# Transformer block: differential attention, feed-forward, gated convolution, mixture of experts

A Trainium2 kernel in raw Bass, and a series of changes to it. Each change is traced through the code, then its result is given.

The kernel runs in stages: `prepare` loads and conditions weights, then `project`, `attend`, `merge_and_ffn`, `convolve` and `experts` work on groups of tokens, heads or sequences, with unrolled turns. Across the stages the sync engine moves tiles between HBM and SBUF, the tensor engine transposes and multiplies into PSUM, the scalar engine applies functions and copies, the vector engine normalises and combines, and the Pool engine computes powers and masks. Order comes from counted semaphores: a producer raises one on completion, and a consumer waits for a count computed from the turn and the step. `Chain` does the same for results that an engine reads back itself. Two-slot buffers and shared PSUM banks are reused only after a count shows that their last reader has finished.

## The inputs

The reference program's inputs, by name, type and shape:

~~~text
L0_attn_x: float32 [8, 1024, 256]
L0_attn_Wq1: float32 [256, 256]
L0_attn_Wq2: float32 [256, 256]
L0_attn_Wk1: float32 [256, 256]
L0_attn_Wk2: float32 [256, 256]
L0_attn_Wv: float32 [256, 512]
L0_attn_Wo: float32 [512, 256]
L0_attn_lq1: float32 [16, 16]
L0_attn_lk1: float32 [16, 16]
L0_attn_lq2: float32 [16, 16]
L0_attn_lk2: float32 [16, 16]
L0_ffn_W1: float32 [1024, 256]
L0_ffn_b1: float32 [1024]
L0_ffn_W2: float32 [256, 1024]
L0_ffn_b2: float32 [256]
L1_attn_W1: float32 [256, 512]
L1_attn_b1: float32 [512]
L1_attn_W2: float32 [256, 256]
L1_attn_b2: float32 [256]
L1_attn_conv_shared_weight: float32 [16, 15]
L1_ffn_gate_w: float32 [16, 256]
L1_ffn_gate_b: float32 [16]
L1_ffn_We1: float32 [16, 256, 128]
L1_ffn_be1: float32 [16, 128]
L1_ffn_We2: float32 [16, 128, 256]
L1_ffn_be2: float32 [16, 256]
L1_ffn_We3: float32 [16, 256, 128]
L1_ffn_be3: float32 [16, 128]
L1_ffn_ws1: float32 [256, 256]
L1_ffn_bs1: float32 [256]
L1_ffn_ws2: float32 [256, 256]
L1_ffn_bs2: float32 [256]
L1_ffn_ws3: float32 [256, 256]
L1_ffn_bs3: float32 [256]
~~~

## The kernel

This version passes the check below. Parts that the changes do not touch are left out, as marked.

~~~python
import math
from contextlib import ExitStack
import concourse.bass as bass
from concourse import mybir
F32, BF16 = mybir.dt.float32, mybir.dt.bfloat16
ALU, ACT, AX = mybir.AluOpType, mybir.ActivationFunctionType, mybir.AxisListType
P = 128
B, S, E = 8, 1024, 256
H, D = 16, 16
VD = 2 * D
VC = VD + 1
EC = E // P
GT = 4
GN = GT * P
G = B * S // GN
GB = S // GN
SB = S // P
MATS = 4
FF = 4 * E
FM = FF // P
K = 15
PAD = K // 2
NE, NG, INTER, NSH = 16, 4, 128, 2
NX = NE + NSH
EPG = NE // NG
EPS = 1e-5
LAM_INIT = 0.8 - 0.6 * math.exp(-0.3 * (12 - 1))
MASKED = -1e30
BIG = 1e30
class Chain:
    def __init__(self, eng, sem, per_turn=0):
        self.eng, self.sem, self.per, self.base, self.n = eng, sem, per_turn, 0, 0
    def turn(self, g):
        assert self.n in (0, self.per), (self.n, self.per)
        self.base, self.n = g * self.per, 0
    def mark(self, ins):
        ins.then_inc(self.sem, 1)
        self.n += 1
    def wait(self):
        self.eng.wait_ge(self.sem, self.base + self.n)
    def link(self, ins):
        self.mark(ins)
        self.wait()
def at(ap, g):
    one = ap[g:g + 1] if isinstance(g, int) else ap[bass.ds(g, 1)]
    names = [f"d{n}" for n in range(len(ap.shape) - 1)]
    return one.rearrange(f"a {' '.join(names)} -> (a {names[0]}) {' '.join(names[1:])}")
def turns(eng, n, unroll, body):
    for r in range(unroll):
        body(r, 0, r, unroll)
# ... lines 51 to 53 left out
    i = n // unroll - 1
    for r in range(unroll):
        body(i * unroll + r, i, r, unroll - 1 - r)
def wait_pos(eng, sem, value):
    if not isinstance(value, int) or value > 0:
        eng.wait_ge(sem, value)
def wait_apart(eng, go, sem, value):
    if isinstance(value, int):
        eng.wait_ge(sem, value)
        return
    with eng.register() as count:
        eng.reg_mov(count, value)
        eng.wait_ge(go, 1)
        eng.wait_ge(sem, count)
class Mem:
    def __init__(self, nc, ctx, tag):
        self.nc, self.ctx, self.tag = nc, ctx, tag
    def sb(self, name, shape, dt=F32):
        return self.ctx.enter_context(self.nc.sbuf_tensor(f"{self.tag}_{name}", shape, dt))
    def ps(self, name, shape=(P, 512)):
        return self.ctx.enter_context(self.nc.psum_tensor(f"{self.tag}_{name}", list(shape), F32))
    def sem(self, name):
        return self.nc.semaphore(f"{self.tag}_{name}").__enter__()
    def sems(self, name, n):
        return [self.sem(f"{name}{i}") for i in range(n)]
def mean_var(v, chain, go, src, stats, mv, tiles):
    for t in range(tiles):
        chain.mark(v.bn_stats(stats[:, t, :], src(t)))
    wait_apart(v, go, chain.sem, chain.base + chain.n)
    for t in range(tiles):
        chain.mark(v.bn_aggr(mv[:, t, :], stats[:, t, :]))
    chain.wait()
def bcast(ap, shape):
    return ap.to_broadcast(shape)
def prepare(nc, m, I, C):
    with ExitStack() as ctx:
# ... lines 90 to 104 left out
        def _(sp):
# ... lines 106 to 109 left out
            for h in range(H):
                r = h * D % P
                sp.dma_start(C["filt"][r:r + D, h * D // P, :],
                             I["cw"][h, :].partition_broadcast(D)).then_inc(small, 16)
            for n, name in enumerate(("lq1", "lk1", "lq2", "lk2")):
                sp.dma_start(lqk[:, n, :], I[name].rearrange("h d -> (h d)").partition_broadcast(P)).then_inc(small, 16)
            n0 = 0
            for name in ("xw1", "xw3"):
                we, ws = {"xw1": ("We1", "ws1"), "xw3": ("We3", "ws3")}[name]
                for c in range(EC):
                    sp.dma_start(C[name][:, c, 0:NE], I[we].rearrange("e (c p) n -> c p e n", p=P)[c]).then_inc(C["s_moe"], 16)
                    sp.dma_start(C[name][:, c, NE:NX], I[ws].rearrange("(c p) (x n) -> c p x n", p=P, x=NSH)[c]).then_inc(C["s_moe"], 16)
                    n0 += 2
            sp.dma_start(C["xw2"][:, 0:NE], I["We2"].rearrange("e p n -> p e n")).then_inc(C["s_moe"], 16)
            sp.dma_start(C["xw2"][:, NE:NX], I["ws2"].rearrange("(x p) n -> p x n", p=P)).then_inc(C["s_moe"], 16)
            sp.dma_start(C["xb1"][:], I["xb1"]).then_inc(C["s_moe"], 16)
            sp.dma_start(C["xb3"][:], I["xb3"]).then_inc(C["s_moe"], 16)
            sp.dma_start(C["xb2"][:], I["be2"]).then_inc(C["s_moe"], 16)
            sp.dma_start(C["bs2"][:], I["bs2"].partition_broadcast(P)).then_inc(C["s_moe"], 16)
            sp.dma_start(C["gw"][:], I["gw"].rearrange("(c p) e -> p c e", p=P)).then_inc(C["s_moe"], 16)
# ... lines 130 to 161 left out
        def _(pe):
            pe.wait_ge(vec, 3)
            nc.tensor.matmul(psum[:, 0:2], ones[:], part[:], start=True, stop=True).then_inc(tot, 1)
        @block.scalar
        def _(act):
# ... lines 167 to 171 left out
        def _(v):
            ch = Chain(v, vec)
            v.sem_inc(C["go"], 1)
            ch.mark(v.memset(ones[:], 1.0))
            v.wait_ge(wload, 32)
            w = [C["w1t"][:].rearrange("p c n -> p (c n)"), C["w2t"][:].rearrange("p c n -> p (c n)")]
            for n in range(2):
                ch.mark(v.tensor_reduce(part[:, n:n + 1], w[n], AX.X, ALU.add, apply_absolute_value=True))
            assert ch.n == 3
            v.wait_ge(small, 16 * (H + 4))
            for n in range(2):
                ch.link(v.tensor_tensor(lqk[:, 2 * n, :], lqk[:, 2 * n, :], lqk[:, 2 * n + 1, :], ALU.mult))
                ch.mark(v.tensor_reduce(lsum[:, n, :], lqk[:, 2 * n, :].rearrange("p (h d) -> p h d", h=H), AX.X, ALU.add))
            ch.link(v.tensor_reduce(fmax[:], C["filt"][:], AX.X, ALU.max))
            assert ch.n == 8
            v.tensor_tensor(C["filt"][:], C["filt"][:], bcast(fmax[:].unsqueeze(2), [P, EC, K]), ALU.subtract).then_inc(vec, 1)
# ... lines 188 to 205 left out
def project(nc, I, C, x_in, parts, values):
    with ExitStack() as ctx:
# ... lines 208 to 223 left out
        NQ = MATS * EC
# ... lines 225 to 229 left out
        def _(sp):
            for g in range(2):
                sp.dma_start(x[:, g], at(xg, g)).then_inc(x_loaded[g], 16)
            def body(g, i, r, left):
                if left >= 2:
                    sp.wait_ge(xn_ready, g + 1)
                    sp.dma_start(x[:, r], at(xg, g + 2)).then_inc(x_loaded[r], 16)
                for n in range(NQ):
                    sp.wait_ge(parts_ready, g * NQ + n + 1)
                    sp.dma_start(part_dst(i, r, n), pt[:, n % 4]).then_inc(part_stored[n % 4], 16)
                sp.wait_ge(v_copied, g * GT + GT + 2)
                sp.dma_start(value_dst(i, r), vs[:, r].rearrange("p h t v -> p h (t v)")).then_inc(v_stored[r], 16)
            def part_dst(i, r, n):
                m0, c0 = n // EC, n % EC
# ... lines 244 to 248 left out
            for n in range(4):
                sp.wait_ge(part_stored[n], 16 * (G * NQ // 4 + 1))
            for r in range(2):
                sp.wait_ge(v_stored[r], 16 * (G // 2 + 1))
        @block.gpsimd
        def _(pool):
            pool.memset(vs[:, :, :, :, VD:VC].rearrange("p s h t o -> p (s h t) o"), 1.0).then_inc(ones_set, 1)
            def rstd_of(g):
                pool.wait_ge(var_ready, g + 1)
                nc.gpsimd.tensor_tensor(rstd[:], var[:], C["neghalf"][:, 0:GT], ALU.pow).then_inc(rstd_ready, 1)
            rstd_of(0)
            turns(pool, G, 2, lambda g, i, r, left: rstd_of(g + 1) if left else None)
        @block.vector
# ... lines 262 to 265 left out
            def pre(g, r):
                st.turn(g)
                v.wait_ge(x_loaded[r], pre_load(g))
                mean_var(v, st, C["go"], lambda t: x[:, r, t], stats, mv, GT)
                v.tensor_scalar(var[:], mv[:, :, 1], EPS, None, ALU.add).then_inc(var_ready, 1)
                v.wait_ge(rstd_ready, g + 1)
                for t in range(GT):
                    ins = v.tensor_scalar(xn[:, t], x[:, r, t], mv[:, t, 0:1], rstd[:, t:t + 1], ALU.subtract, ALU.mult)
                ins.then_inc(xn_ready, 1)
# ... lines 275 to 277 left out
            def body(g, i, r, left):
                sp_.turn(g)
                for n in range(NQ):
                    if n == 4 and left:
                        loads["n"] = 16 * (i + 1 + r)
                        pre(g + 1, (r + 1) % 2)
                    v.wait_ge(hi_ready, g * NQ + n + 1)
                    v.tensor_tensor(rest[:, n % 2], qk[n % 4][:], pt[:, n % 4, 0], ALU.subtract).then_inc(qk_split, 1)
                    v.wait_ge(qk_split, g * NQ + n + 1 + 4)
                    sp_.link(v.tensor_copy(pt[:, n % 4, 1], rest[:, n % 2]))
                    v.tensor_tensor(pt[:, n % 4, 2], rest[:, n % 2], pt[:, n % 4, 1], ALU.subtract).then_inc(parts_ready, 1)
# ... lines 289 to 292 left out
        def _(act):
# ... lines 294 to 297 left out
            act.sem_inc(v_copied, 2)
            act.wait_ge(ones_set, 1)
            def xt_copy(g, r):
                for c in range(EC):
                    act.wait_ge(tp_ready, g * EC + c + 1)
                    act.activation(xt[:, r, c], tp[c][:], ACT.Copy).then_inc(xt_ready, 1)
            def body(g, i, r, left):
                for n in range(NQ):
                    act.wait_ge(qk_ready, g * NQ + n + 1)
                    act.wait_ge(part_stored[n % 4], 16 * (g * (NQ // 4) + n // 4 + 1))
                    act.activation(pt[:, n % 4, 0], qk[n % 4][:], ACT.Copy).then_inc(hi_ready, 1)
                if left:
                    xt_copy(g + 1, (r + 1) % 2)
                act.wait_ge(v_stored[r], 16 * (i + 1))
                for t in range(GT):
                    act.wait_ge(v_ready, g * GT + t + 1)
                    act.activation(vs[:, r, :, t, 0:VD], vp[t % 2][:].rearrange("p (h v) -> p h v", h=H),
                                   ACT.Copy).then_inc(v_copied, 1)
# ... lines 316 to 326 left out
            def body(g, i, r, left):
                pe.wait_ge(xt_ready, (g + 1) * EC)
                for n in range(NQ):
                    pe.wait_ge(qk_split, g * NQ + n + 1)
                    for c in range(EC):
                        ins = nc.tensor.matmul(qk[n % 4][:], C["wqk"][:, n // EC, c, n % EC * P:(n % EC + 1) * P],
                                               xt[:, r, c], start=(c == 0), stop=(c == EC - 1))
                    ins.then_inc(qk_ready, 1)
                if left:
                    transposes(g + 1)
                for t in range(GT):
                    pe.wait_ge(v_copied, g * GT + t + 1)
                    for c in range(EC):
                        ins = nc.tensor.matmul(vp[t % 2][:], xt[:, r, c, t * P:(t + 1) * P], C["wv"][:, c],
                                               start=(c == 0), stop=(c == EC - 1))
                    ins.then_inc(v_ready, 1)
            transposes(0)
            turns(pe, G, 2, body)
def attend(nc, I, C, parts, values, heads):
    PAIRS = [(0, 0), (0, 1), (1, 0), (1, 1), (0, 2), (2, 0)]
    KR = len(PAIRS) * D
    SL = 4
    T = B * H
    HB = GN // P
    SCALE = 1.0 / math.sqrt(D)
    MB = 64
    OW = MB + VC
    ST = [(half, j, mp, max(0, j - HB * half) * P) for half in (1, 0) for j in range(HB * (half + 1)) for mp in range(2)]
    NST = len(ST)
    at_st = {(half, j): n for n, (half, j, mp, off) in enumerate(ST) if mp}
    NSEL = 2 * 2 * HB
    ITEMS = [(mp, i) for mp in range(2) for k in range(HB) for i in (HB + k, k)]
    NI = len(ITEMS)
    ITEM_AT = [0, 2, 4, 6, 8, 10, 12, 14, 16, 18, 19, 20, 21, 22, 23, 23]
    LAG = 5
# ... lines 362 to 364 left out
    with ExitStack() as ctx:
# ... lines 366 to 387 left out
        LOADS = 16 * (2 * len(PAIRS) + 1)
        PLACED = 16 * 3
# ... lines 390 to 406 left out
            def body(t, i, r, left):
                if left >= 1:
                    place(t + 1, (r + 1) % SL)
                if left >= 3:
                    wait_pos(sp, pv_done[0], t)
                    load(t + 3, (r + 3) % SL)
                if not isinstance(t, int) or t:
                    store(t - 1, (r - 1) % 2)
# ... lines 415 to 423 left out
        def _(pe):
# ... lines 425 to 437 left out
            def scores(t, s, n):
                half, j, mp, off = ST[n]
                wait_pos(pe, exp_done, t * NST + n - 1)
                nc.tensor.matmul(stp[n % 2][:, off:GN], ops[:, s, 2 + mp, j * P:(j + 1) * P],
                                 ops[:, s, mp, half * GN + off:(half + 1) * GN], start=True, stop=True).then_inc(st_ready, 1)
            def pv(t, s, half, j):
                last = HB * (half + 1) - 1
                if j == 0:
                    wait_pos(pe, o_copied[half], t)
                pe.wait_ge(exp_done, t * NST + at_st[half, j] + 1)
                off = max(0, j - HB * half) * P
                if j >= HB * half:
# ... lines 450 to 463 left out
            def body(t, i, r, left):
# ... lines 465 to 467 left out
                if left >= 2:
                    pe.wait_ge(loaded[s2], LOADS * (i + 1 + (r >= 2)))
                for n in range(NST):
                    scores(t, s, n)
# ... lines 472 to 501 left out
        def _(act):
# ... lines 503 to 506 left out
            def body(t, i, r, left):
                for n, (half, j, mp, off) in enumerate(ST):
                    if j == 0 and mp == 0:
                        wait_pos(act, pv_done[half], t)
                    act.wait_ge(st_ready, t * NST + n + 1)
                    act.activation(pr[half][:, mp, j, off:GN], stp[n % 2][:, off:GN], ACT.Exp, scale=SCALE).then_inc(exp_done, 1)
                    if n == COPY0_AT and not (isinstance(t, int) and t == 0):
                        copy_o(t - 1, 0)
                copy_o(t, 1)
# ... lines 516 to 518 left out
        @block.gpsimd
        def _(pool):
            pool.memset(ops[KR:KR + 3, :, :, :].rearrange("p s m n -> p (s m n)"), 1.0).then_inc(ones_set, 1)
            def body(t, i, r, left):
                for n, (half, j, mp, off) in enumerate(ST):
                    if j >= HB * half:
                        wait_apart(pool, ones_set, exp_done, t * NST + n + 1)
                        d = pr[half][:, mp, j, off:off + P]
                        pool.affine_select(out=d, in_=d, compare_op=ALU.is_ge, fill=0.0, base=0,
                                           pattern=[[1, P]], channel_multiplier=-1).then_inc(masked, 1)
            turns(pool, T, SL, body)
        @block.vector
        def _(v):
# ... lines 532 to 540 left out
            def max_parts(t, s, uses):
                mc.turn(t)
                v.wait_ge(mt_ready, t + 1)
                v.tensor_scalar(mneg[:, 0], tp[0:2 * SB, 0:P], -1.0, None, ALU.mult).then_inc(mt_read, 1)
                v.wait_ge(mt_read, t + 1)
                if not isinstance(uses, int) or uses:
# ... lines 547 to 551 left out
            def norm(t, q, uses, half):
# ... lines 553 to 559 left out
                nch.link(v.tensor_scalar(rl[:, :, 1], rl[:, :, 1], lam, None, ALU.mult))
                v.tensor_tensor(o12[:, 1], o[:, :, MB:MB + VD], bcast(rl[:, :, 1:2], [P, HB, VD]), ALU.mult).then_inc(ot_read, 1)
                v.wait_ge(ot_read, k + 1)
                wait_pos(v, o_stored[q], 16 * uses)
                v.tensor_tensor(ofin[:, q, half * HB:(half + 1) * HB], o12[:, 0], o12[:, 1], ALU.add).then_inc(head_ready, 1)
            def body(t, i, r, left):
                if left >= 1:
                    max_parts(t + 1, r, i + 1)
                for n in range(NI):
                    if left >= 2:
                        reduce_item(t + 2, n)
                    if n in NORM_AT and not (isinstance(t, int) and t == 0):
                        norm(t - 1, (r - 1) % 2, 2 * i + (r - 1) // 2, NORM_AT[n])
            NORM_AT = {1: 1, 6: 0}
# ... lines 574 to 590 left out
def merge_and_ffn(nc, I, C, heads, x_in, x_out):
    HC = H * VD // P
    with ExitStack() as ctx:
# ... lines 594 to 614 left out
        NTP = HC + EC
# ... lines 616 to 621 left out
            def body(g, i, r, left):
                sp.wait_ge(x1_ready, g + 1)
                if left >= 2:
                    load(g + 2, i + 1, r)
                sp.wait_ge(out_ready, g + 1)
                sp.dma_start(at(og, g), xo[:, r]).then_inc(x_stored[r], 16)
# ... lines 628 to 638 left out
            def body(g, i, r, left):
                if left:
                    serve_a(3 + 4 * g)
                power.serve(nc, pool, var[:], rstd[:], 3 + 4 * g + (3 if left else 0))
# ... lines 643 to 645 left out
        def _(pe):
            pe.wait_ge(C["s_ffn"], 48)
            def transposed(src, n):
                pass
            def merge(g, base):
                pe.wait_ge(on_ready, g + 1)
                for c in range(HC):
                    wait_pos(pe, tp_copied, base + c - 1)
                    for t in range(GT):
                        ins = nc.tensor.transpose(tp[c % 2][:, t * P:(t + 1) * P], on[:, t, c * P:(c + 1) * P], C["ident"][:])
                    ins.then_inc(tp_ready, 1)
                for t in range(GT):
                    pe.wait_ge(tp_copied, base + HC)
                    if t % 2 == 0:
                        wait_pos(pe, ya_read, g)
# ... lines 661 to 663 left out
                    ins.then_inc(ya_ready, 1)
            def turn_x(g, base):
                pe.wait_ge(xn_ready, g + 1)
                for c in range(EC):
                    pe.wait_ge(tp_copied, base + HC + c - 1)
                    for t in range(GT):
                        ins = nc.tensor.transpose(tp[c % 2][:, t * P:(t + 1) * P], xn[:, t, c * P:(c + 1) * P], C["ident"][:])
                    ins.then_inc(tp_ready, 1)
            def body(g, i, r, left):
                pe.wait_ge(tp_copied, (g + 1) * NTP)
                for n in range(FM):
                    pe.wait_ge(gelu_done, g * FM + n + 1)
                    for c in range(EC):
                        ins = nc.tensor.matmul(hp[n % 2][:], C["w1t"][:, c, n * P:(n + 1) * P], xt[:, c], start=(c == 0), stop=(c == EC - 1))
                    ins.then_inc(hid_ready, 1)
                if left:
                    merge(g + 1, (g + 1) * NTP)
                pe.wait_ge(gelu_done, (g + 1) * FM + 2)
                for t in range(GT):
                    if t % 2 == 0:
                        wait_pos(pe, yo_read, 2 * g - 1 + t // 2)
                    for n in range(FM):
                        ins = nc.tensor.matmul(yo[t // 2][:, t % 2 * E:(t % 2 + 1) * E], ht[:, n, t * P:(t + 1) * P],
                                               C["w2t"][:, n], start=(n == 0), stop=(n == FM - 1))
                    ins.then_inc(yo_ready, 1)
                if left:
                    turn_x(g + 1, (g + 1) * NTP)
# ... lines 691 to 694 left out
        def _(act):
            act.sem_inc(gelu_done, 2)
            def group(g, base):
                act.wait_ge(centred, g + 1)
                act.activation(sq[:], xc[:], ACT.Square).then_inc(squared, 1)
                for c in range(HC):
                    act.wait_ge(tp_ready, base + c + 1)
                    act.activation(mt[:, c], tp[c % 2][:], ACT.Copy).then_inc(tp_copied, 1)
            def x_group(base):
                for c in range(EC):
                    act.wait_ge(tp_ready, base + HC + c + 1)
                    act.activation(xt[:, c], tp[c % 2][:], ACT.Copy).then_inc(tp_copied, 1)
            def body(g, i, r, left):
                for n in range(FM):
                    act.wait_ge(hid_ready, g * FM + n + 1)
                    act.activation(ht[:, n], hp[n % 2][:], ACT.Gelu, bias=C["b1"][:, n:n + 1]).then_inc(gelu_done, 1)
                    if n == FM // 2 and left:
                        act.wait_ge(centred, g + 2)
                        act.activation(sq[:], xc[:], ACT.Square).then_inc(squared, 1)
                if left:
                    for c in range(HC):
                        act.wait_ge(tp_ready, (g + 1) * NTP + c + 1)
                        act.activation(mt[:, c], tp[c % 2][:], ACT.Copy).then_inc(tp_copied, 1)
                    x_group((g + 1) * NTP)
            group(0, 0)
            x_group(0)
            turns(act, G, 2, body)
        @block.vector
        def _(v):
            for r in range(2):
                v.sem_inc(x_stored[r], 16)
            hch, ach, bch, cch = Chain(v, hc, 4), Chain(v, s1, 3 * GT - 1), Chain(v, s2, 2 * GT), Chain(v, s3, 2 * GT + GT)
            def head_norm(g, r, uses, k):
                hch.turn(g)
                v.wait_ge(h_loaded[r], 16 * uses)
                src = os_[:, r].rearrange("p h t v -> p (h t) v")
                shape = [P, H * GT, VD]
                hch.link(v.tensor_reduce(hm[:], src, AX.X, ALU.add))
# ... lines 733 to 738 left out
                dst = on[:].rearrange("p t (h v) -> p h t v", h=H)
                hrv = hr[:].rearrange("p (h t) -> p h t", h=H)
                for t in range(GT):
                    ins = v.tensor_tensor(dst[:, :, t], xc[:].rearrange("p (h t) v -> p h t v", h=H)[:, :, t],
                                          bcast(hrv[:, :, t:t + 1], [P, H, VD]), ALU.mult)
                ins.then_inc(on_ready, 1)
            def merged(g, r, uses, k):
                ach.turn(g)
                bch.turn(g)
                v.wait_ge(ya_ready, (g + 1) * GT)
                y = lambda t: ya[t // 2][:, t % 2 * E:(t % 2 + 1) * E]
                mean_var(v, ach, C["go"], y, stats, mv, GT)
                power.ask(v, v.tensor_scalar(var[:], mv[:, :, 1], EPS, None, ALU.add), k)
                for t in range(GT):
                    ins = v.tensor_scalar(yn[:, t], y(t), mv[:, t, 0:1], rstd[:, t:t + 1], ALU.subtract, ALU.mult)
                    if t == GT - 1:
                        ins.then_inc(ya_read, 1)
                    else:
                        ach.mark(ins)
                v.wait_ge(ya_read, g + 1)
                v.wait_ge(x_loaded[r], 16 * uses)
                v.tensor_tensor(x1[:, r], xs[:, r], yn[:], ALU.add).then_inc(x1_ready, 1)
                v.wait_ge(x1_ready, g + 1)
                mean_var(v, bch, C["go"], lambda t: x1[:, r, t], stats, mv, GT)
                power.ask(v, v.tensor_scalar(var[:], mv[:, :, 1], EPS, None, ALU.add), k + 1)
                for t in range(GT):
                    ins = v.tensor_scalar(xn[:, t], x1[:, r, t], mv[:, t, 0:1], rstd[:, t:t + 1], ALU.subtract, ALU.mult)
                ins.then_inc(xn_ready, 1)
            def finish(g, i, r, k):
# ... lines 768 to 778 left out
                v.wait_ge(x_stored[r], 16 * (i + 1))
                cch.wait()
                v.tensor_tensor(xo[:, r], x1[:, r], yb[:], ALU.add).then_inc(out_ready, 1)
            def body(g, i, r, left):
                if left:
                    head_norm(g + 1, (r + 1) % 2, i + 1 + r, 3 + 4 * g)
                    merged(g + 1, (r + 1) % 2, i + 1 + r, 3 + 4 * g + 1)
                finish(g, i, r, 3 + 4 * g + (3 if left else 0))
# ... lines 787 to 789 left out
def convolve(nc, I, C, x_in, x_out):
    NT = 5
    TILES = [(c, h) for c in range(EC) for h in range(GB)]
    NTL = len(TILES)
    with ExitStack() as ctx:
# ... lines 795 to 816 left out
            def body(b, i, r, left):
                sp.wait_ge(out_ready, b + 1)
                sp.dma_start(at(og, b), xo[:, r]).then_inc(x_stored[r], 16)
                if left >= 2:
                    sp.dma_start(xs[:, r], at(xg, b + 2)).then_inc(x_loaded[r], 16)
# ... lines 822 to 827 left out
        def _(pool):
            def body(b, i, r, left):
                if left:
                    power.serve(nc, pool, var[:], rstd[:], 1 + 2 * b)
                power.serve(nc, pool, var[:], rstd[:], 1 + 2 * b + (1 if left else 0))
            power.serve(nc, pool, var[:], rstd[:], 0)
            turns(pool, B, 2, body)
        @block.tensor
        def _(pe):
            pe.wait_ge(C["s_conv"], 64)
            pe.wait_ge(edges, 2 + EC * NT)
            def gates(b):
                pe.wait_ge(xn_ready, b + 1)
                for n, (c, h) in enumerate(TILES):
                    wait_pos(pe, tp_copied, b * NTL + n - 1)
                    for t in range(GT):
                        ins = nc.tensor.transpose(tp[n % 2][:, t * P:(t + 1) * P], xn[:, h * GT + t, c * P:(c + 1) * P], C["ident"][:])
                    ins.then_inc(tp_ready, 1)
                pe.wait_ge(tp_copied, (b + 1) * NTL)
                for n, (c, h) in enumerate(TILES):
                    for dst, ready, read, col in ((gpp, g_ready, sig_done, E), (ap, a_ready, glu_done, 0)):
                        wait_pos(pe, read, b * NTL + n)
                        for k in range(EC):
                            ins = nc.tensor.matmul(dst[:], C["cw1"][:, k, col + c * P:col + (c + 1) * P],
                                                   xt[:, k, h * GN:(h + 1) * GN], start=(k == 0), stop=(k == EC - 1))
                        ins.then_inc(ready, 1)
            def body(b, i, r, left):
                pe.wait_ge(glu_done, (b + 1) * NTL)
                for n, (c, h) in enumerate(TILES):
                    wait_pos(pe, taps_read, b * NTL + n - 1)
                    for k in range(NT):
                        ins = nc.tensor.matmul(tap[n % 2][:], dg[:, c, k], gp[:, c, h * GN + k:(h + 1) * GN + k],
                                               start=(k == 0), stop=(k == NT - 1))
                    ins.then_inc(taps_ready, 1)
                if left:
                    gates(b + 1)
                pe.wait_ge(acc_ready, (b + 1) * NTL)
                for t in range(SB):
                    if t % 2 == 0:
                        wait_pos(pe, yo_read, b * (SB // 2) + t // 2 - 1)
                    for c in range(EC):
                        ins = nc.tensor.matmul(yo[t // 2 % 2][:, t % 2 * E:(t % 2 + 1) * E], acc[:, c, t * P:(t + 1) * P],
                                               C["cw2"][:, c], start=(c == 0), stop=(c == EC - 1))
                    ins.then_inc(yo_ready, 1)
# ... lines 872 to 874 left out
        def _(act):
            def gates(b):
                for n, (c, h) in enumerate(TILES):
                    act.wait_ge(tp_ready, b * NTL + n + 1)
                    act.activation(xt[:, c, h * GN:(h + 1) * GN], tp[n % 2][:], ACT.Copy).then_inc(tp_copied, 1)
                wait_pos(act, glu_done, b * NTL)
                for n, (c, h) in enumerate(TILES):
                    act.wait_ge(g_ready, b * NTL + n + 1)
                    act.activation(sg[:, c, h * GN:(h + 1) * GN], gpp[:], ACT.Sigmoid, bias=C["cb1"][:, EC + c:EC + c + 1])\
                        .then_inc(sig_done, 1)
# ... lines 885 to 887 left out
        def _(v):
# ... lines 889 to 891 left out
            v.memset(gp[:, :, 0:PAD], 0.0).then_inc(edges, 1)
            v.memset(gp[:, :, PAD + S:], 0.0).then_inc(edges, 1)
            for c in range(EC):
                for k in range(NT):
                    v.tensor_scalar(dg[:, c, k], C["ident"][:], C["filt"][:, c, k:k + 1], None, ALU.mult).then_inc(edges, 1)
            v.wait_ge(edges, 2 + EC * NT)
            pch, tch, ych = Chain(v, s1, 2 * SB), Chain(v, s2, (K - NT - 2) * NTL), Chain(v, s3, 3 * SB)
            def pre(b, r, uses, k):
                pch.turn(b)
                v.wait_ge(x_loaded[r], 16 * uses)
                mean_var(v, pch, C["go"], lambda t: xs[:, r, t], stats, mv, SB)
                power.ask(v, v.tensor_scalar(var[:], mv[:, :, 1], EPS, None, ALU.add), k)
                for t in range(SB):
                    ins = v.tensor_scalar(xn[:, t], xs[:, r, t], mv[:, t, 0:1], rstd[:, t:t + 1], ALU.subtract, ALU.mult)
                ins.then_inc(xn_ready, 1)
            def glu(b):
                wait_pos(v, acc_ready, b * NTL)
                for n, (c, h) in enumerate(TILES):
                    v.wait_ge(a_ready, b * NTL + n + 1)
                    v.wait_ge(sig_done, b * NTL + n + 1)
                    v.scalar_tensor_tensor(out=gp[:, c, PAD + h * GN:PAD + (h + 1) * GN], in0=ap[:], scalar=C["cb1"][:, c:c + 1],
                                           in1=sg[:, c, h * GN:(h + 1) * GN], op0=ALU.add, op1=ALU.mult).then_inc(glu_done, 1)
            def body(b, i, r, left):
                if left:
                    pre(b + 1, (r + 1) % 2, i + 1 + r, 1 + 2 * b)
                tch.turn(b)
                v.wait_ge(glu_done, (b + 1) * NTL)
                for k in range(NT, K):
                    for n, (c, h) in enumerate(TILES):
                        a = acc[:, c, h * GN:(h + 1) * GN]
                        if k == NT:
                            v.wait_ge(taps_ready, b * NTL + n + 1)
                        elif k == NT + 1:
                            v.wait_ge(taps_read, b * NTL + n + 1)
                        else:
                            v.wait_ge(s2, tch.base + (k - NT - 2) * NTL + n + 1)
                        ins = v.scalar_tensor_tensor(out=a, in0=gp[:, c, h * GN + k:(h + 1) * GN + k],
                                                     scalar=C["filt"][:, c, k:k + 1], in1=tap[n % 2][:] if k == NT else a,
                                                     op0=ALU.mult, op1=ALU.add)
                        if k == NT:
                            ins.then_inc(taps_read, 1)
                        elif k == K - 1:
                            ins.then_inc(acc_ready, 1)
                        else:
                            tch.mark(ins)
                if left:
                    glu(b + 1)
                ych.turn(b)
                wait_pos(v, out_ready, b)
                for n in range(SB // 2):
                    v.wait_ge(yo_ready, b * SB + 2 * n + 2)
                    v.tensor_tensor(yb[:, 2 * n:2 * n + 2], yo[n % 2][:].rearrange("p (t e) -> p t e", t=2),
                                    bcast(C["cb2"][:].unsqueeze(1), [P, 2, E]), ALU.add).then_inc(yo_read, 1)
                v.wait_ge(yo_read, (b + 1) * (SB // 2))
                mean_var(v, ych, C["go"], lambda t: yb[:, t], stats, mv, SB)
                power.ask(v, v.tensor_scalar(var[:], mv[:, :, 1], EPS, None, ALU.add), 1 + 2 * b + (1 if left else 0))
                for t in range(SB):
                    ych.mark(v.tensor_scalar(yb[:, t], yb[:, t], mv[:, t, 0:1], rstd[:, t:t + 1], ALU.subtract, ALU.mult))
                v.wait_ge(x_stored[r], 16 * (i + 1))
                ych.wait()
                v.tensor_tensor(xo[:, r], xs[:, r], yb[:], ALU.add).then_inc(out_ready, 1)
            pre(0, 0, 1, 0)
            glu(0)
            turns(v, B, 2, body)
def experts(nc, I, C, x_in, x_out):
    NEXT_AT = 9
    with ExitStack() as ctx:
# ... lines 959 to 985 left out
            def body(g, i, r, left):
                sp.wait_ge(out_ready, g + 1)
                sp.dma_start(at(og, g), xo[:, r]).then_inc(x_stored[r], 16)
                if left >= 2:
                    sp.dma_start(xs[:, r], at(xg, g + 2)).then_inc(x_loaded[r], 16)
# ... lines 991 to 996 left out
        def _(pool):
            pool.memset(comb[:, :, :, NE:NX].rearrange("p s t e -> p (s t) e"), 1.0).then_inc(c18, 1)
            def body(g, i, r, left):
                if left:
                    power.serve(nc, pool, var[:], rstd[:], 1 + 2 * g)
                power.serve(nc, pool, var[:], rstd[:], 1 + 2 * g + (1 if left else 0))
            power.serve(nc, pool, var[:], rstd[:], 0)
            turns(pool, G, 2, body)
        @block.tensor
        def _(pe):
            pe.wait_ge(C["s_moe"], C["n_moe"])
            def inputs(g, r):
                pe.wait_ge(xn_ready, g + 1)
                wait_pos(pe, be_read, 2 * g)
                for c in range(EC):
                    for t in range(GT):
                        ins = nc.tensor.transpose(tp[c][:, t * P:(t + 1) * P], xn[:, t, c * P:(c + 1) * P], C["ident"][:])
                    ins.then_inc(tp_ready, 1)
                pe.wait_ge(xt_ready, (g + 1) * EC)
                for t in range(GT):
# ... lines 1017 to 1032 left out
            def down(g, x):
                n = g * NX + x
                pe.wait_ge(h_done, n + 1)
                for t in range(GT):
                    if t % 2 == 0:
                        wait_pos(pe, y_read, GT * n - 2 + t)
                    nc.tensor.matmul(yp[t // 2][:, t % 2 * E:(t % 2 + 1) * E], hh[:, x % 2, t * P:(t + 1) * P],
                                     C["xw2"][:, x], start=True, stop=True).then_inc(y_ready, 1)
            def biases(g, r, n):
                pe.wait_ge(ct_copied, g + 1)
                if n:
                    pe.wait_ge(be_read, 2 * g + 1)
                for t in (2 * n, 2 * n + 1):
                    ins = nc.tensor.matmul(tp[1][:, t % 2 * E:(t % 2 + 1) * E], combt[:, r, t * P:(t + 1) * P], C["xb2"][:],
                                           start=True, stop=True)
                ins.then_inc(be_ready, 1)
            def body(g, i, r, left):
                pe.wait_ge(xt_ready, (g + 1) * EC)
                for x in range(NX):
                    hidden(g, r, x)
                    if x == 1:
                        routing(g, r)
                    if x in (3, 5):
                        biases(g, r, (x - 3) // 2)
                    if x:
                        down(g, x - 1)
                    if x == NEXT_AT and left:
                        inputs(g + 1, (r + 1) % 2)
                down(g, NX - 1)
            inputs(0, 0)
            turns(pe, G, 2, body)
        @block.scalar
        def _(act):
            def inputs(g, r):
                for c in range(EC):
                    act.wait_ge(tp_ready, g * EC + c + 1)
                    act.activation(xt[:, r, c], tp[c][:], ACT.Copy).then_inc(xt_ready, 1)
            def exps(g):
                act.wait_ge(lg_shift, g + 1)
                act.activation(ex[:], lg[:], ACT.Exp).then_inc(exp_done, 1)
            def body(g, i, r, left):
                for x in range(NX):
                    n = g * NX + x
                    act.wait_ge(h1_ready, n + 1)
                    wait_pos(act, h_done, n - 1)
                    act.activation(si[:, x % 2], h1[x % 2][:], ACT.Silu, bias=C["xb1"][:, x:x + 1]).then_inc(silu_done, 1)
                    if x == 1:
                        act.wait_ge(ct_ready, g + 1)
                        act.activation(combt[:, r], tp[0][0:NE, :], ACT.Copy).then_inc(ct_copied, 1)
                    if x == NEXT_AT and left:
                        inputs(g + 1, (r + 1) % 2)
                    if x == NEXT_AT + 2 and left:
                        exps(g + 1)
# ... lines 1086 to 1089 left out
        def _(v):
# ... lines 1091 to 1094 left out
            def pre(g, r, uses, k):
                pch.turn(g)
                v.wait_ge(x_loaded[r], 16 * uses)
                mean_var(v, pch, C["go"], lambda t: xs[:, r, t], stats, mv, GT)
                power.ask(v, v.tensor_scalar(var[:], mv[:, :, 1], EPS, None, ALU.add), k)
                for t in range(GT):
                    ins = v.tensor_scalar(xn[:, t], xs[:, r, t], mv[:, t, 0:1], rstd[:, t:t + 1], ALU.subtract, ALU.mult)
                ins.then_inc(xn_ready, 1)
# ... lines 1103 to 1108 left out
            def route(g, r):
                v.wait_ge(exp_done, g + 1)
                T3 = [P, GT, NE]
                rc.link(v.tensor_reduce(sm[:], ex[:], AX.X, ALU.add))
# ... lines 1113 to 1136 left out
            def gate(g, x):
                n = g * NX + x
                v.wait_ge(h3_ready, n + 1)
                v.wait_ge(silu_done, n + 1)
                wait_pos(v, y_ready, GT * (n - 1))
                v.scalar_tensor_tensor(out=hh[:, x % 2], in0=h3[x % 2][:], scalar=C["xb3"][:, x:x + 1], in1=si[:, x % 2],
                                       op0=ALU.add, op1=ALU.mult).then_inc(h_done, 1)
            def add(g, r, x):
                n = g * NX + x
                if x == 0:
                    wait_pos(v, out_ready, g)
                for t in range(GT):
                    if t % 2 == 0:
                        v.wait_ge(y_ready, GT * n + t + 2)
                    if x:
                        v.wait_ge(y_read, GT * (n - 1) + t + 1)
                    v.scalar_tensor_tensor(out=ya[:, t], in0=yp[t // 2][:, t % 2 * E:(t % 2 + 1) * E],
                                           scalar=comb[:, r, t, x:x + 1], in1=C["bs2"][:] if x == 0 else ya[:, t],
                                           op0=ALU.mult, op1=ALU.add).then_inc(y_read, 1)
            def body(g, i, r, left):
                v.wait_ge(comb_ready, g + 1)
                for x in range(NX):
                    gate(g, x)
                    if x:
                        add(g, r, x - 1)
                    if x in (4, 6):
                        n = (x - 4) // 2
                        v.wait_ge(be_ready, 2 * g + n + 1)
                        v.wait_ge(y_read, GT * (g * NX + x))
                        v.tensor_tensor(ya[:, 2 * n:2 * n + 2], ya[:, 2 * n:2 * n + 2],
                                        tp[1][:].rearrange("p (t e) -> p t e", t=2), ALU.add).then_inc(be_read, 1)
                        v.wait_ge(be_read, 2 * g + n + 1)
                    if x == 5 and left:
                        pre(g + 1, (r + 1) % 2, i + 1 + r, 1 + 2 * g)
                    if x == NEXT_AT + 1 and left:
                        shift(g + 1)
                    if x == NEXT_AT + 3 and left:
                        route(g + 1, (r + 1) % 2)
                add(g, r, NX - 1)
                v.wait_ge(y_read, GT * NX * (g + 1))
                ych.turn(g)
                mean_var(v, ych, C["go"], lambda t: ya[:, t], stats, mv, GT)
                power.ask(v, v.tensor_scalar(var[:], mv[:, :, 1], EPS, None, ALU.add), 1 + 2 * g + (1 if left else 0))
                for t in range(GT):
                    ych.mark(v.tensor_scalar(yb[:, t], ya[:, t], mv[:, t, 0:1], rstd[:, t:t + 1], ALU.subtract, ALU.mult))
                v.wait_ge(x_stored[r], 16 * (i + 1))
                ych.wait()
                v.tensor_tensor(xo[:, r], xs[:, r], yb[:], ALU.add).then_inc(out_ready, 1)
            pre(0, 0, 1, 0)
# ... lines 1186 to 1188 left out
def program(nc, I, out):
    with ExitStack() as ctx:
        m = Mem(nc, ctx, "c")
        C = {
# ... lines 1193 to 1204 left out
        parts = nc.dram_tensor("parts", (3, MATS, B * E, S), BF16, kind="Internal").ap()
        values = nc.dram_tensor("values", (B * H, P, SB * VC), F32, kind="Internal").ap()
        heads = nc.dram_tensor("heads", (B * H, P, SB * VD), F32, kind="Internal").ap()
# ... lines 1208 to 1210 left out
        x2 = nc.dram_tensor("x2", (B * S, E), F32, kind="Internal").ap()
        x3 = nc.dram_tensor("x3", (B * S, E), F32, kind="Internal").ap()
# ... lines 1213 to 1234 left out
def kernel(**inputs):
# ... lines 1236 to 1240 left out
    for name, a in layouts({k: np.asarray(v) for k, v in inputs.items()}).items():
        arrays[f"in_{name}"] = np.ascontiguousarray(a)
        aps[name] = nc.dram_tensor(f"in_{name}", a.shape, mybir.dt.from_np(a.dtype), kind="ExternalInput").ap()
    out = nc.dram_tensor("out_x", (B * S, E), F32, kind="ExternalOutput").ap()
# ... lines 1245 to 1248 left out
~~~

## The check

Each version is built for the chip and then run in the instruction-level simulator with its race detector on. The run must end, and the outputs must be finite and agree with the reference within bounds. A version can fail by a data race (a PSUM bank conflict among them), a semaphore race, a deadlock, NaN or inf, wrong values, a read of memory that it has not written, or a refusal by the build. The simulator fills memory that was never written with NaN and refuses most reads of bytes that still belong to an earlier tile.

## Change 1, to the kernel above

~~~diff
--- before.py
+++ after.py
@@ -1146,8 +1146,7 @@
                 if x == 0:
                     wait_pos(v, out_ready, g)
                 for t in range(GT):
-                    if t % 2 == 0:
-                        v.wait_ge(y_ready, GT * n + t + 2)
+                    v.wait_ge(y_ready, GT * n + t + 1)
                     if x:
                         v.wait_ge(y_read, GT * (n - 1) + t + 1)
                     v.scalar_tensor_tensor(out=ya[:, t], in0=yp[t // 2][:, t % 2 * E:(t % 2 + 1) * E],
~~~

In `add` of `experts`, the vector engine now waits on `y_ready` before every `t`, for one matmul at a time, instead of once per pair. Two things are to be checked: whether no matmul of `down` writes a bank of `yp` while the vector engine reads that bank's other half, and whether each count `GT * n + t + 1` covers the matmul that filled the half being read.

`down` fills `yp[0]` with two matmuls: `t` 0 writes columns 0–255 and `t` 1 writes columns 256–511, together 2048 bytes per partition. Its `y_read` wait stands under `if t % 2 == 0`, so matmul 1 follows matmul 0 with no wait. For expert 0 of group 0, `add` now reads the first half once `y_ready` is 1. `gate(g, 1)` ahead of it asks for `GT * (n - 1)` = 0 of `y_ready`, and `hidden(g, r, 1)` is issued before `down(g, 0)`. Nothing therefore orders matmul 1's write against this read. The Trainium skill's PSUM page says that two engines in the same bank and quadrant collide even on disjoint columns.

Each matmul raises `y_ready` by 1, four per expert, and matmuls complete in program order. `GT * n + t + 1` therefore does cover the half being read.

The count protects the bytes and leaves the bank open. The first `add` races with matmul 1 on `yp[0]`, and `t` 2 stands the same way against matmul 3 on `yp[1]`.

Verdict: it fails with a data race.

Result: the version failed with a data race.

~~~text
PsumBankConflict: PSUM bank conflict (core 0): DVE READ(moe_y0) and the earlier PE WRITE(moe_y0) both use PSUM bank 4, partitions 0-31, and nothing orders them: the earlier instruction is PE instruction #14911 and engine DVE is only synchronized with PE instructions through #14910. Two engines may not access one 2048-byte PSUM bank within the same 32-partition quadrant at the same time, reads included and whether or not their bytes overlap (here partitions 0-127 on PE and 0-127 on DVE): the bank is one single-ported RAM per partition and the hardware does not arbitrate. On trn2 the NEFF runs to completion and NRT reports TRAINIUM_NC_ERROR_TYPE_PSUM_COLLISION (NRT_EXEC_COMPLETED_WITH_ERR, code 1004), a colliding read can return corrupted data and a colliding Activation or DVE write is mostly dropped; measured for every pairing of a PE write, an Activation read or write and a DVE read or write in one block, clean across quadrants and across banks. Order the two with a semaphore wait, or put them on different banks. (neuron-cc's scheduler fences such pairs, in a pass concourse does not run; Tile serializes the accesses to each PSUM bank.)
[cut]
~~~

## Change 2, to the kernel above

~~~diff
--- before.py
+++ after.py
@@ -57,14 +57,6 @@
 def wait_pos(eng, sem, value):
     if not isinstance(value, int) or value > 0:
         eng.wait_ge(sem, value)
-def wait_apart(eng, go, sem, value):
-    if isinstance(value, int):
-        eng.wait_ge(sem, value)
-        return
-    with eng.register() as count:
-        eng.reg_mov(count, value)
-        eng.wait_ge(go, 1)
-        eng.wait_ge(sem, count)
 class Mem:
     def __init__(self, nc, ctx, tag):
         self.nc, self.ctx, self.tag = nc, ctx, tag
@@ -79,7 +71,8 @@
 def mean_var(v, chain, go, src, stats, mv, tiles):
     for t in range(tiles):
         chain.mark(v.bn_stats(stats[:, t, :], src(t)))
-    wait_apart(v, go, chain.sem, chain.base + chain.n)
+    v.wait_ge(go, 1)
+    chain.wait()
     for t in range(tiles):
         chain.mark(v.bn_aggr(mv[:, t, :], stats[:, t, :]))
     chain.wait()
@@ -522,7 +515,8 @@
             def body(t, i, r, left):
                 for n, (half, j, mp, off) in enumerate(ST):
                     if j >= HB * half:
-                        wait_apart(pool, ones_set, exp_done, t * NST + n + 1)
+                        pool.wait_ge(ones_set, 1)
+                        pool.wait_ge(exp_done, t * NST + n + 1)
                         d = pr[half][:, mp, j, off:off + P]
                         pool.affine_select(out=d, in_=d, compare_op=ALU.is_ge, fill=0.0, base=0,
                                            pattern=[[1, P]], channel_multiplier=-1).then_inc(masked, 1)
@@ -1007,7 +1001,7 @@
             pe.wait_ge(C["s_moe"], C["n_moe"])
             def inputs(g, r):
                 pe.wait_ge(xn_ready, g + 1)
-                wait_pos(pe, be_read, 2 * g)
+                wait_pos(pe, be_read, g)
                 for c in range(EC):
                     for t in range(GT):
                         ins = nc.tensor.transpose(tp[c][:, t * P:(t + 1) * P], xn[:, t, c * P:(c + 1) * P], C["ident"][:])
~~~

`wait_apart` is removed in favour of plain waits on `go`, `ones_set`, the chain and `exp_done`, and `inputs` in `experts` waits for `be_read` at `g` instead of `2 * g`. Two things are to be checked: whether the transposes into `tp[1]` follow the vector engine's last bias read of it, and whether the plain waits reach the same counts in `mean_var` and before `affine_select`.

The second bias add of group `g` reads `tp[1]` at `x == 6` and raises `be_read` to `2 * g + 2`; the vector engine waits for that count before it issues `gate(g, 7)`. `inputs(g + 1, (r + 1) % 2)` comes at `x == NEXT_AT`, 9, after `down(g, 8)`. That call's `pe.wait_ge(h_done, n + 1)` needs `g * NX + 9`, which `gate(g, 8)` supplies. The bias read is thus finished before the transposes start, and the weaker wait at `g + 1` loses nothing. `inputs(0, 0)` precedes every bias.

In `mean_var`, `chain.wait()` waits for `self.base + self.n`, the value that `wait_apart` was given. `go` is raised by `v.sem_inc(C["go"], 1)` in `prepare`, and the removed register branch also waited for 1.

Before `affine_select`, Pool waits for `ones_set` at 1, raised by its own `memset`, and for `exp_done` at `t * NST + n + 1`, the exponential of the block it masks. `act.wait_ge(st_ready, t * NST + n + 1)` already gives a plain wait such an expression. Both places keep their counts.

Verdict: it passes the check.

Result: the version passed the check.

## Change 3, on top of change 2

~~~diff
--- before.py
+++ after.py
@@ -717,7 +717,7 @@
         def _(v):
             for r in range(2):
                 v.sem_inc(x_stored[r], 16)
-            hch, ach, bch, cch = Chain(v, hc, 4), Chain(v, s1, 3 * GT - 1), Chain(v, s2, 2 * GT), Chain(v, s3, 2 * GT + GT)
+            hch, ach, bch, cch = Chain(v, hc, 5), Chain(v, s1, 2 * GT + GT), Chain(v, s2, 2 * GT), Chain(v, s3, 2 * GT + GT)
             def head_norm(g, r, uses, k):
                 hch.turn(g)
                 v.wait_ge(h_loaded[r], 16 * uses)
@@ -736,6 +736,8 @@
                     ins = v.tensor_tensor(dst[:, :, t], xc[:].rearrange("p (h t) v -> p h t v", h=H)[:, :, t],
                                           bcast(hrv[:, :, t:t + 1], [P, H, VD]), ALU.mult)
                 ins.then_inc(on_ready, 1)
+                hch.n += 1
+                v.sem_inc(hc, 1)
             def merged(g, r, uses, k):
                 ach.turn(g)
                 bch.turn(g)
@@ -749,6 +751,8 @@
                         ins.then_inc(ya_read, 1)
                     else:
                         ach.mark(ins)
+                ach.n += 1
+                v.sem_inc(s1, 1)
                 v.wait_ge(ya_read, g + 1)
                 v.wait_ge(x_loaded[r], 16 * uses)
                 v.tensor_tensor(x1[:, r], xs[:, r], yn[:], ALU.add).then_inc(x1_ready, 1)
@@ -889,7 +893,7 @@
                 for k in range(NT):
                     v.tensor_scalar(dg[:, c, k], C["ident"][:], C["filt"][:, c, k:k + 1], None, ALU.mult).then_inc(edges, 1)
             v.wait_ge(edges, 2 + EC * NT)
-            pch, tch, ych = Chain(v, s1, 2 * SB), Chain(v, s2, (K - NT - 2) * NTL), Chain(v, s3, 3 * SB)
+            pch, tch, ych = Chain(v, s1, 2 * SB), Chain(v, s2, (K - NT - 1) * NTL), Chain(v, s3, 3 * SB)
             def pre(b, r, uses, k):
                 pch.turn(b)
                 v.wait_ge(x_loaded[r], 16 * uses)
@@ -899,7 +903,6 @@
                     ins = v.tensor_scalar(xn[:, t], xs[:, r, t], mv[:, t, 0:1], rstd[:, t:t + 1], ALU.subtract, ALU.mult)
                 ins.then_inc(xn_ready, 1)
             def glu(b):
-                wait_pos(v, acc_ready, b * NTL)
                 for n, (c, h) in enumerate(TILES):
                     v.wait_ge(a_ready, b * NTL + n + 1)
                     v.wait_ge(sig_done, b * NTL + n + 1)
@@ -918,7 +921,7 @@
                         elif k == NT + 1:
                             v.wait_ge(taps_read, b * NTL + n + 1)
                         else:
-                            v.wait_ge(s2, tch.base + (k - NT - 2) * NTL + n + 1)
+                            v.wait_ge(s2, tch.base + tch.n - NTL + 1)
                         ins = v.scalar_tensor_tensor(out=a, in0=gp[:, c, h * GN + k:(h + 1) * GN + k],
                                                      scalar=C["filt"][:, c, k:k + 1], in1=tap[n % 2][:] if k == NT else a,
                                                      op0=ALU.mult, op1=ALU.add)
@@ -928,6 +931,8 @@
                             ins.then_inc(acc_ready, 1)
                         else:
                             tch.mark(ins)
+                tch.n += NTL
+                v.sem_inc(s2, NTL)
                 if left:
                     glu(b + 1)
                 ych.turn(b)
@@ -1032,22 +1037,23 @@
                         wait_pos(pe, y_read, GT * n - 2 + t)
                     nc.tensor.matmul(yp[t // 2][:, t % 2 * E:(t % 2 + 1) * E], hh[:, x % 2, t * P:(t + 1) * P],
                                      C["xw2"][:, x], start=True, stop=True).then_inc(y_ready, 1)
-            def biases(g, r, n):
+            def biases(g, r):
                 pe.wait_ge(ct_copied, g + 1)
-                if n:
-                    pe.wait_ge(be_read, 2 * g + 1)
-                for t in (2 * n, 2 * n + 1):
-                    ins = nc.tensor.matmul(tp[1][:, t % 2 * E:(t % 2 + 1) * E], combt[:, r, t * P:(t + 1) * P], C["xb2"][:],
-                                           start=True, stop=True)
-                ins.then_inc(be_ready, 1)
+                for n in range(2):
+                    if n:
+                        pe.wait_ge(be_read, 2 * g + 1)
+                    for t in (2 * n, 2 * n + 1):
+                        ins = nc.tensor.matmul(tp[1][:, t % 2 * E:(t % 2 + 1) * E], combt[:, r, t * P:(t + 1) * P], C["xb2"][:],
+                                               start=True, stop=True)
+                    ins.then_inc(be_ready, 1)
             def body(g, i, r, left):
                 pe.wait_ge(xt_ready, (g + 1) * EC)
                 for x in range(NX):
                     hidden(g, r, x)
                     if x == 1:
                         routing(g, r)
-                    if x in (3, 5):
-                        biases(g, r, (x - 3) // 2)
+                    if x == 3:
+                        biases(g, r)
                     if x:
                         down(g, x - 1)
                     if x == NEXT_AT and left:
@@ -1140,8 +1146,7 @@
                 if x == 0:
                     wait_pos(v, out_ready, g)
                 for t in range(GT):
-                    if t % 2 == 0:
-                        v.wait_ge(y_ready, GT * n + t + 2)
+                    v.wait_ge(y_ready, GT * n + t + 1)
                     if x:
                         v.wait_ge(y_read, GT * (n - 1) + t + 1)
                     v.scalar_tensor_tensor(out=ya[:, t], in0=yp[t // 2][:, t % 2 * E:(t % 2 + 1) * E],
@@ -1153,13 +1158,13 @@
                     gate(g, x)
                     if x:
                         add(g, r, x - 1)
-                    if x in (4, 6):
-                        n = (x - 4) // 2
-                        v.wait_ge(be_ready, 2 * g + n + 1)
-                        v.wait_ge(y_read, GT * (g * NX + x))
-                        v.tensor_tensor(ya[:, 2 * n:2 * n + 2], ya[:, 2 * n:2 * n + 2],
-                                        tp[1][:].rearrange("p (t e) -> p t e", t=2), ALU.add).then_inc(be_read, 1)
-                        v.wait_ge(be_read, 2 * g + n + 1)
+                    if x == 4:
+                        for n in range(2):
+                            v.wait_ge(be_ready, 2 * g + n + 1)
+                            v.wait_ge(y_read, GT * (g * NX + 4))
+                            v.tensor_tensor(ya[:, 2 * n:2 * n + 2], ya[:, 2 * n:2 * n + 2],
+                                            tp[1][:].rearrange("p (t e) -> p t e", t=2), ALU.add).then_inc(be_read, 1)
+                        v.wait_ge(be_read, 2 * g + 2)
                     if x == 5 and left:
                         pre(g + 1, (r + 1) % 2, i + 1 + r, 1 + 2 * g)
                     if x == NEXT_AT + 1 and left:
~~~

Chain counts gain `sem_inc` padding, `glu` loses its `acc_ready` wait, the `s2` wait derives from `tch.n`, both `biases` steps move to one expert, and `y_ready` is waited per `t`. Two things are to be checked: whether the `s2` wait covers the previous write of each `acc` tile at every `k`, and whether `be_read` can reach `2 * g + 1` while the tensor engine waits inside `biases`.

`tch` takes `NTL` = 4 marks at each `k` from 6 to 13. Up to `k` 13, `tch.n` before tile `n` is `4 * (k - 6) + n`, so the new value is `4 * (k - 7) + n + 1`, that tile's previous write. At `k` 14 the instruction raises `acc_ready` and marks nothing, so `tch.n` stays 32 and all four tiles wait for 29. Tile 1's write at `k` 13 is mark 30, so its read of `acc` is uncovered: a data race. In the Trainium skill's VectorE measurements one intervening op removed such stale reads; three intervene here, so, going by those measurements, this race breaks the check's rule only.

At `x == 3`, `biases` waits for `be_read` before `down(g, 2)` is issued. In group 0 `y_ready` is then 8, while `add(g, r, 2)` needs 9 before the vector engine reaches `x == 4`. `be_read` stays 0: a deadlock.

The per-`t` `y_ready` wait also exposes a bank of `yp`, and `glu` is unordered behind the `k` 14 reads. All these come later: `glu(b + 1)` follows the `k` loop, and `experts` follows `convolve`.

Verdict: it fails with a data race.

Result: the version failed with a data race.

~~~text
RaceCondition: Single-core race (core 0)
READ(cnv_acc) without proper synchronization with prior op WRITE(cnv_acc) which is DVE instruction #5544, but this READ is only synchronized with DVE instructions through #5543.
Prior Instruction I-10037 : DVE TensorScalarPtr wait:S[cnv_s2]>=26 out=[dt.float32@cnv_acc_set+512:[[2048, 128], [1, 512]]] in=[dt.float32@cnv_gp_set+525:[[2076, 128], [1, 512]], dt.float32@c_filt_set+13:[[30, 128], [1, 1]], dt.float32@cnv_acc_set+512:[[2048, 128], [1, 512]]] op0=AluOpType.mult reverse0=False op1=AluOpType.add reverse1=False apply_transpose=False is_tensor_scalar_addr=False is_scalar_tensor_tensor=True is_tensor_tensor_scan=False negate_second_output=False  update:S[cnv_s2]++1
[cut]
~~~

## Change 4, to the kernel above

~~~diff
--- before.py
+++ after.py
@@ -1159,13 +1159,13 @@
                     gate(g, x)
                     if x:
                         add(g, r, x - 1)
-                    if x in (4, 6):
-                        n = (x - 4) // 2
-                        v.wait_ge(be_ready, 2 * g + n + 1)
-                        v.wait_ge(y_read, GT * (g * NX + x))
-                        v.tensor_tensor(ya[:, 2 * n:2 * n + 2], ya[:, 2 * n:2 * n + 2],
-                                        tp[1][:].rearrange("p (t e) -> p t e", t=2), ALU.add).then_inc(be_read, 1)
-                        v.wait_ge(be_read, 2 * g + n + 1)
+                    if x == 4:
+                        for n in range(2):
+                            v.wait_ge(be_ready, 2 * g + n + 1)
+                            v.wait_ge(y_read, GT * (g * NX + 4))
+                            v.tensor_tensor(ya[:, 2 * n:2 * n + 2], ya[:, 2 * n:2 * n + 2],
+                                            tp[1][:].rearrange("p (t e) -> p t e", t=2), ALU.add).then_inc(be_read, 1)
+                        v.wait_ge(be_read, 2 * g + 2)
                     if x == 5 and left:
                         pre(g + 1, (r + 1) % 2, i + 1 + r, 1 + 2 * g)
                     if x == NEXT_AT + 1 and left:
~~~

The vector engine now adds both bias halves to `ya` at `x == 4`, while the tensor engine still issues `biases` at experts 3 and 5. Two things are to be checked: whether the tensor engine can reach the second `biases` while the vector engine waits for `be_ready` at `x == 4`, and whether each bias add is ordered against the `add` calls that write and read the same `ya`.

At `x == 4` the vector engine has issued `gate(g, 4)` and `add(g, r, 3)`; its first bias add raises `be_read` to `2 * g + 1`, and it then waits for `be_ready` at `2 * g + 2`. The tensor engine still has `hidden(g, r, 5)` ahead of the second `biases`. In the kernel, `gate(g, 5)` waits for `h3_ready` of expert 5 with the vector engine just as far on, so expert 5's hidden step needs nothing later from it. `down(g, 3)`, ahead of it, needs gate 3 and the reads of `add(g, r, 2)`, all issued. The second `biases` finds `be_read` at `2 * g + 1`, refills `tp[1]` after the first read and raises `be_ready`. The wait ends.

Four `add` increments per expert make `GT * (g * NX + 4)` the count after `add(g, r, 3)`, so both bias adds follow every earlier write of `ya`. They touch `ya[:, 0:2]` and `ya[:, 2:4]`, which are disjoint. `v.wait_ge(be_read, 2 * g + 2)` then holds `add(g, r, 4)` behind both. Each use of `ya` is ordered.

Verdict: it passes the check.

Result: the version passed the check.
